# A change to a kernel

A Trainium2 kernel in raw Bass. Each change is traced through the code before it is run; then its result is given, and at the end why.

## The inputs

From the reference program:

~~~python
kernel_name = 'mk_gnn_preln_d1_gnn_r8_954763'
_drawn_inputs = setup_inputs
def setup_inputs(seed: int=0):
    np.random.seed(seed)
    _w = jnp.asarray
    def _rec_inputs():
        import jax
        import jax.numpy as jnp
        _gk = jax.random.key(seed)
        x = -0.000202 + 1 * jax.random.normal(jax.random.fold_in(_gk, 1), (12500, 128), jnp.float32)
        src = jax.random.randint(jax.random.fold_in(_gk, 2), (400000,), 0, 12500, jnp.int32)
        dst = jax.random.randint(jax.random.fold_in(_gk, 3), (400000,), 0, 12500, jnp.int32)
        _o = jnp.argsort(dst, stable=True)
        src = src[_o]
        dst = dst[_o]
        return (x, src, dst)
    x, src, dst = _rec_inputs()
    def _L0_gnn_setup():
        import jax, jax.numpy as jnp
        import numpy as np
        N_NODES = 6250
        N_EDGES = 100000
        DIM = 128
        BN_EPS = 1e-05
        key = jax.random.key(seed)
        ks = jax.random.split(key, 12)
        d = DIM
        s = 1.0 / np.sqrt(d)
        x = jax.random.normal(ks[0], (N_NODES, d), dtype=jnp.float32)
        edge_index = jax.random.randint(ks[1], (2, N_EDGES), 0, N_NODES, dtype=jnp.int64)
        W_msg = jax.random.uniform(ks[2], (d, d), jnp.float32, -s, s)
        b_msg = jax.random.uniform(ks[3], (d,), jnp.float32, -s, s)
        sa = 1.0 / np.sqrt(2 * d)
        W_att = jax.random.uniform(ks[4], (2 * d, 1), jnp.float32, -sa, sa)
        b_att = jax.random.uniform(ks[5], (1,), jnp.float32, -sa, sa)
        W_ih = jax.random.uniform(ks[6], (3 * d, d), jnp.float32, -s, s)
        b_ih = jax.random.uniform(ks[7], (3 * d,), jnp.float32, -s, s)
        W_hh = jax.random.uniform(ks[8], (3 * d, d), jnp.float32, -s, s)
        b_hh = jax.random.uniform(ks[9], (3 * d,), jnp.float32, -s, s)
        gamma = jnp.ones((d,), jnp.float32)
        beta = jnp.zeros((d,), jnp.float32)
        return {'x': x, 'edge_index': edge_index, 'W_msg': W_msg, 'b_msg': b_msg, 'W_att': W_att, 'b_att': b_att, 'W_ih': W_ih, 'b_ih': b_ih, 'W_hh': W_hh, 'b_hh': b_hh, 'gamma': gamma, 'beta': beta}
    _L0_gnn_all = _L0_gnn_setup()
    _L0_gnn_in = {k: v for k, v in _L0_gnn_all.items() if k in ('W_msg', 'b_msg', 'W_att', 'b_att', 'W_ih', 'b_ih', 'W_hh', 'b_hh', 'gamma', 'beta')}
    del _L0_gnn_all
    return {'x': x, 'src': src, 'dst': dst, 'L0_gnn_W_msg': _L0_gnn_in['W_msg'], 'L0_gnn_b_msg': _L0_gnn_in['b_msg'], 'L0_gnn_W_att': _L0_gnn_in['W_att'], 'L0_gnn_b_att': _L0_gnn_in['b_att'], 'L0_gnn_W_ih': _L0_gnn_in['W_ih'], 'L0_gnn_b_ih': _L0_gnn_in['b_ih'], 'L0_gnn_W_hh': _L0_gnn_in['W_hh'], 'L0_gnn_b_hh': _L0_gnn_in['b_hh'], 'L0_gnn_gamma': _L0_gnn_in['gamma'], 'L0_gnn_beta': _L0_gnn_in['beta']}
def setup_inputs(seed=0):
    import zlib
    import numpy as np
    out = dict(_drawn_inputs(seed))
    spreads = {'L0_gnn_gamma': (1.0, 0.2), 'L0_gnn_beta': (0.0, 0.1)}
    factors = {'L0_gnn_b_ih': 4.688, 'L0_gnn_b_hh': 4.889}
    for name, (base, spread) in spreads.items():
        noise = np.random.default_rng([zlib.crc32(name.encode()), seed]).standard_normal(out[name].shape)
        drawn = base * np.exp(spread * noise) if base else spread * noise
        out[name] = jnp.asarray(drawn.astype(out[name].dtype))
    for name, factor in factors.items():
        out[name] = (out[name] * factor).astype(out[name].dtype)
    return out
~~~

## The kernel

This version passes the check below. Parts that the changes do not touch are left out, as marked.

~~~python
from contextlib import ExitStack
import concourse.bass as bass
from concourse import mybir
F32 = mybir.dt.float32
BF16 = mybir.dt.bfloat16
I32 = mybir.dt.int32
U32 = mybir.dt.uint32
ALU = mybir.AluOpType
ACT = mybir.ActivationFunctionType
AX_X = mybir.AxisListType.X
ENGINE = mybir.EngineType
P = 128
CHUNK = 512
TPC = CHUNK // P
EPS = 1e-5
BLOCKS = 52
UNITS = BLOCKS + 1
STEPS_U = 40
SET = 40
GROUP = 10
GROUPS_S = SET // GROUP
SPARSE = 1480
SETS = SPARSE // SET
GROUPS = SPARSE // GROUP
LAST_TILES = 10
WIN = 64
PAIR = 2
PAIRS_B = P // PAIR
BATCH = 8
BEATS = PAIRS_B // BATCH
PER_BEAT = STEPS_U // BEATS
PARTS = 36
PARTS_AT = 3
DENSE_AT = 7
SET_LAG = 2
GRU_AT = (2, 10, 18, 26, 33)
RZ_AT = (8, 16, 23, 32, 39)
U_AT = (10, 18, 25, 34, 40)
N_AT = (13, 21, 28, 37, 43)
NEW_AT = (15, 23, 30, 39, 45)
NEW_BACK_AT = 22
ROWS_RING = 10
GATES_RING = 8
GATES_EARLY = 8
ZEROED = 384
STEP = 128
BOUNDED = "node ids: 0 to the number of nodes by their definition, then held at the first dense node"
def first_tile(u):
    return (SPARSE - LAST_TILES) * u // BLOCKS if u <= BLOCKS else SPARSE
def tiles_before(u, s):
    n = first_tile(u + 1) - first_tile(u)
    return first_tile(u) + (min(s, n) if u == BLOCKS else s * n // STEPS_U)
def tile_at(u, s):
    t = tiles_before(u, s)
    return t if tiles_before(u, s + 1) > t else None
def groups_before(u, s):
    if u == BLOCKS and s > LAST_TILES + SET_LAG:
        return GROUPS
    return GROUPS_S * (max(0, tiles_before(u, s) - SET_LAG) // SET)
def scattered_at(t):
    k, i = t // SET, t % SET
    if k == 0 or i > 3:
        return (t,)
    return ((), (), (t - 2, t - 1), (t - 1, t))[i]
def groups_needed(j):
    return min(GROUPS, 16 * (j // 5) + (6, 9, 12, 15, 18)[j % 5])
def gru_jobs(steps):
    jobs, at, gathered = [], {}, 0
    for u in range(UNITS):
        for slot, s in enumerate(GRU_AT):
            if slot in ((4,) if u == BLOCKS else (1, 3)):
                continue
            ready = sum(1 for j in range(gathered, steps) if groups_needed(j) <= groups_before(u, s))
            if slot == 0 and u >= 2:
                job = ("dense", u - 2)
            elif slot and ready >= (2 if slot == 2 and u < BLOCKS else 1):
                job = ("gather", gathered)
                gathered += 1
            else:
                continue
            at[u, slot] = len(jobs)
            jobs.append(job)
    jobs.append(("dense", BLOCKS - 1))
    jobs += [("gather", j) for j in range(gathered, steps)]
    return jobs, at
def dense_at(u, s):
    return (u + 1, s - DENSE_AT) if s >= DENSE_AT else (u, s + STEPS_U - DENSE_AT)
def slices_of(part, total):
    return range(part * total // PARTS, (part + 1) * total // PARTS)
def up(n, m):
    return -(-n // m) * m
def tiles_of(width):
    return [(j, min(P, width - j * P)) for j in range(-(-width // P))]
def wait_reuse(engine, semaphore, times):
    if not (isinstance(times, int) and times <= 0):
        engine.wait_ge(semaphore, times)
def gnn_program(nc, x, src, dst, W_msg, b_msg, W_att, b_att, W_ih, b_ih, W_hh, b_hh, gamma, beta, out):
    NODES, D = x.shape
    EDGES = src.shape[0]
    assert D == P and EDGES % P == 0
    TILES = EDGES // P
    ROW = D + 1
    WIDE = D + 2
    HI = -(-NODES // P)
    CHUNKS = -(-NODES // CHUNK)
    LAST = NODES - (CHUNKS - 1) * CHUNK
    D0 = NODES - BLOCKS * P
    GEDGES = GROUP * P
    GROWS = GROUPS // 2
    STEPS = -(-D0 // STEP)
    LAST_STEP = D0 - (STEPS - 1) * STEP
    KEYS = 2 * HI
    QCOLS = -(-BLOCKS * PAIRS_B // P)
    QHALF = -(-QCOLS // 2)
    HALVES = (range(0, QHALF), range(QHALF, QCOLS))
    TURNS = -(-QHALF // 4)
    TURNED = 12 + 2 * TURNS
    ALL_TURNED = TURNED + 2 * TURNS
    QTILES = QCOLS * P
    COARSE = next(r for r in range(P, 0, -1) if TILES % r == 0)
    FINE = TILES // COARSE
    JOBS, JOB_AT = gru_jobs(STEPS)
    B_FIRST = up(D0 + P, CHUNK) // P
# ... lines 124 to 128 left out
    table = nc.dram_tensor("node_table", (NODES, ROW), F32, kind="Internal").ap()
    hT_dram = nc.dram_tensor("hT_spill", (P, NODES), F32, kind="Internal").ap()
    b_dram = nc.dram_tensor("dst_scores", (HI * P,), F32, kind="Internal").ap()
    idx_dram = nc.dram_tensor("sparse_src", (P, SPARSE), U32, kind="Internal").ap()
    rel_dram = nc.dram_tensor("sparse_dst", (P, SPARSE), F32, kind="Internal").ap()
    lo_dram = nc.dram_tensor("dense_lo", (P, QTILES), BF16, kind="Internal").ap()
    key_dram = nc.dram_tensor("dense_key", (P, 2 * QTILES), BF16, kind="Internal").ap()
    hn_dram = nc.dram_tensor("dense_new", (P, BLOCKS * P), F32, kind="Internal").ap()
    slow_agg = nc.dram_tensor("slow_agg", (NODES, D), F32, kind="Internal").ap()
    b_row = b_dram.rearrange("(o n) -> o n", o=1)
    b_col = b_dram.rearrange("(n o) -> n o", o=1)
    def width_of(c):
        return LAST if c == CHUNKS - 1 else CHUNK
    with ExitStack() as ctx:
        def sb(name, shape, dt=F32):
            return ctx.enter_context(nc.sbuf_tensor(name, shape, dt))
        def sem(name):
            return ctx.enter_context(nc.semaphore(name))
        def sems(name, n):
            return [sem(f"{name}{i}") for i in range(n)]
        AGG_W = up(D0 + WIN, 4)
        A_W = HI * P
        A1_AT, A0_AT = AGG_W, AGG_W + A_W
        M_AT = A0_AT + A_W
        big = sb("big", [P, M_AT + HI * WIDE])
        def part(at, width, rows=P):
            return big[0:rows, at:at + width]
        agg = part(0, AGG_W)
        LN_AT, KEY_AT = (A0_AT, A1_AT) if BLOCKS % 2 else (A1_AT, A0_AT)
# ... lines 158 to 160 left out
        def place(width, rows=P):
            spot[0] += width
            return part(spot[0] - width, width, rows)
# ... lines 164 to 203 left out
        X_AT = up(NODES, P)
        x_again = part(X_AT, HI * P).rearrange("p (t d) -> p t d", d=P)
        X_EARLY = (A0_AT - X_AT) // CHUNK
        X_DMAS = CHUNKS - 1 + len(tiles_of(LAST))
# ... lines 208 to 223 left out
        s_h = place(P)
        ones_end = place(P)
        ident_end = place(P)
        small = sb("small", [P, 12])
        eps, b_rz, gamma_c, beta_c = small[:, 0:1], small[:, 1:3], small[:, 3:4], small[:, 4:5]
        bad_row, bn_mv, bn = small[:, 5:6], small[:, 6:8], small[:, 8:12]
        ones = sb("ones", [P, P])[:, :]
        ident = sb("ident", [P, P])[:, :]
        lane = sb("lane", [P, WIN])
        lane_lo = sb("lane_lo", [P, P, 2], BF16)
        lane_key = sb("lane_key", [P, KEYS], BF16)
        gates = sb("gates", [P, 6, P])
        b_gates = sb("b_gates", [P, 6])
        group_at = sb("group_at", [1, GROUPS], I32)
        bad = sb("bad", [P, 6])
        bad_all = sb("bad_all", [1, 1], I32)
        set_idx = sb("set_idx", [P, 2, SET], U32)
        set_rel = sb("set_rel", [P, 2, SET])
        set_lo = sb("set_lo", [P, 2, PAIRS_B], BF16)
        set_key = sb("set_key", [P, 2, 2 * PAIRS_B], BF16)
        set_score = sb("set_score", [P, 2, P])
        set_win = sb("set_win", [P, 2, GROUPS_S, WIN])
        row_ring = sb("row_ring", [P, ROWS_RING, ROW])
        gate_ring = sb("gate_ring", [P, GATES_RING, WIN])
        lo_hot = sb("lo_hot", [P, 2, BATCH // 2, P, 2], BF16)
        key_hot = sb("key_hot", [P, 2, BATCH, HI, 2], BF16)
        h_blk = sb("h_blk", [P, 2, P])
        n_blk = sb("n_blk", [P, P])
        z_blk = sb("z_blk", [P, P])
        agg_blk = sb("agg_blk", [P, P])
        bn_all = sb("bn_all", [P, BLOCKS + STEPS, 6])
        ps = ctx.enter_context(nc.psum_tensor("ps", [P, 8, 512], F32))
        AM_BANK, SP_BANK, LANE_BANK, GRU_BANK = 4, 5, 6, 7
        def ps_rows(b, j):
            return ps[:, 2 + 2 * b + j // 2, (j % 2) * 256:(j % 2) * 256 + WIDE]
        def ps_pairs(q, j):
            return ps[:, 2 * (q % 2) + j // 2, (j % 2) * 256:(j % 2) * 256 + KEYS].rearrange("p (h w) -> p h w", w=2)
        def ps_quad(q):
            return ps[:, 2 * (q % 2):2 * (q % 2) + 2, :].rearrange("p b (t k) -> p (b t) k", t=2)[:, :, 0:KEYS].rearrange(
                "p t (h w) -> p h t w", w=2)
        def ps_window(g):
            return ps[:, SP_BANK, (g % GROUPS_S) * WIN:(g % GROUPS_S + 1) * WIN]
        ps_lane_lo = ps[:, LANE_BANK, 0:P]
        ps_lane_key = ps[:, LANE_BANK, P:P + HI]
        def turn_bank(e):
            return 6 + e % 2 if e < 11 else e % 2 if e < TURNED else (AM_BANK, GRU_BANK)[e % 2]
        def gru_sums(w):
            return [ps[:, GRU_BANK, g * P:g * P + w] for g in range(4)]
        table_consts = sem("table_consts")
        gru_consts = sem("gru_consts")
        ones_made = sem("ones_made")
        consts_made = sem("consts_made")
# ... lines 276 to 310 left out
        bad_summed = sem("bad_summed")
        bad_known = sem("bad_known")
        bases_made = sem("bases_made")
        b_rz_made = sem("b_rz_made")
        agg_zeroed = sem("agg_zeroed")
        set_loaded = sems("set_loaded", 2)
        keys_loaded = sems("keys_loaded", 2)
        score_loaded = sems("score_loaded", 2)
        lanes_kept = sem("lanes_kept")
        gathered = sems("gathered", ROWS_RING)
        gates_ready = sem("gates_ready")
        masks_ready = sem("masks_ready")
        tiles_summed = sem("tiles_summed")
        groups_added = sem("groups_added")
        hots_ready = sem("hots_ready")
        pairs_built = sem("pairs_built")
        pairs_kept = sem("pairs_kept")
        gates_dense = sem("gates_dense")
        block_parts = sem("block_parts")
# ... lines 330 to 372 left out
        def if_slow(eng, engine):
            eng.wait_ge(bad_known, 1)
            _, (total,) = nc.values_load_multi_w_load_instructions(
                bad_all[0:1, 0:1], engines=[engine], min_val=0, max_val=EDGES,
                skip_runtime_bounds_check_because="a count of windows: 0 to their number")
            register = eng.alloc_register(f"slow_{engine.name}")
            eng.reg_mov(register, total)
            return eng.If_ne(register, 0)
        def group_bases(first, n, engine):
            _, values = nc.values_load_multi_w_load_instructions(
                group_at[0:1, bass.ds(first, n)], engines=[engine], min_val=0, max_val=D0,
                skip_runtime_bounds_check_because=BOUNDED)
            return list(values)
        def set_ready(engine, k):
            engine.wait_ge(set_loaded[k % 2], 16 * (2 + GROUPS_S) * (k // 2 + 1))
        def keys_ready(engine, b):
            engine.wait_ge(keys_loaded[b % 2], 32 * (b // 2 + 1))
        def nodes_of(k):
            kind, i = JOBS[k]
            return (D0 + i * P, P) if kind == "dense" else (i * STEP, min(STEP, D0 - i * STEP))
        def entry_of(k):
            kind, i = JOBS[k]
            return i if kind == "dense" else BLOCKS + i
        def new_at(k):
            kind, i = JOBS[k]
            at, w = nodes_of(k)
            return h_blk[:, k % 2, :] if kind == "dense" and i < BLOCKS - 2 else part(at, w)
        def job_at(u, s, steps):
            for slot, step in enumerate(steps):
                v = u - (step // STEPS_U)
                if s == step % STEPS_U and (v, slot) in JOB_AT:
                    return JOB_AT[v, slot]
            return None
        def all_slow_tiles(eng, slow_tile):
            slow_tile(0, 0)
            slow_tile(0, 1)
            with eng.Fori(1, TILES // 2) as q:
                slow_tile(q, 0)
                slow_tile(q, 1)
            slow_tile(TILES // 2, 0)
        block = ctx.enter_context(nc.Block())
        @block.sync
        def _(sp):
            def load_x(c):
                wait_reuse(sp, z_done, c - 3)
                if width_of(c) == CHUNK:
                    sp.dma_start(xbuf[:, c % 4, :, :], x[c * CHUNK:(c + 1) * CHUNK, :].rearrange("(t p) d -> p t d", p=P)
                                 ).then_inc(x_loaded[c % 4], 16)
                else:
                    for j, n in tiles_of(LAST):
                        sp.dma_start(xbuf[0:n, c % 4, j, :], x[c * CHUNK + j * P:c * CHUNK + j * P + n, :]
                                     ).then_inc(x_loaded[c % 4], 16)
            def store_h(c):
                sp.wait_ge(h_done, c + 1)
                sp.dma_start(hT_dram[:, c * CHUNK:c * CHUNK + width_of(c)], hbuf[:, c % 2, 0:width_of(c)]
                             ).then_inc(h_stored[c % 2], 16)
            def store_rows(c):
                sp.wait_ge(rows_done, c + 1)
                if width_of(c) == CHUNK:
                    sp.dma_start(table[c * CHUNK:(c + 1) * CHUNK, :].rearrange("(t p) d -> p t d", p=P),
                                 m_all[:, c * TPC:(c + 1) * TPC, 0:ROW]).then_inc(table_stored, 16)
                else:
                    for j, n in tiles_of(LAST):
                        sp.dma_start(table[c * CHUNK + j * P:c * CHUNK + j * P + n, :],
                                     m_all[0:n, c * TPC + j, 0:ROW]).then_inc(table_stored, 16)
            def store_scores(half):
                rows = (slice(0, B_FIRST), slice(B_FIRST, HI))[half]
                sp.wait_ge(edges_kept, 11 + half)
                sp.dma_start(b_dram.rearrange("(h p) -> h p", p=P)[rows, :], b_turned[half]
                             ).then_inc(scores_stored[half], 16)
            def store_dense(half):
                q = HALVES[half]
                sp.wait_ge(edges_kept, (TURNED, ALL_TURNED)[half])
                sp.dma_start(lo_dram[:, q[0] * P:(q[-1] + 1) * P], lo_out[half].bitcast(BF16)[:, 0:len(q) * P]
                             ).then_inc(dense_stored[half], 16)
                sp.dma_start(key_dram[:, 2 * q[0] * P:2 * (q[-1] + 1) * P], key_out[half].bitcast(BF16)[:, 0:2 * len(q) * P]
                             ).then_inc(dense_stored[half], 16)
            def load_set(k):
                sp.dma_start(set_idx[:, k % 2, :], idx_dram[:, k * SET:(k + 1) * SET]).then_inc(set_loaded[k % 2], 16)
                sp.dma_start(set_rel[:, k % 2, :], rel_dram[:, k * SET:(k + 1) * SET]).then_inc(set_loaded[k % 2], 16)
                for g, base in enumerate(group_bases(k * GROUPS_S, GROUPS_S, ENGINE.SP)):
                    sp.dma_start(set_win[:, k % 2, g, :], b_row[:, bass.ds(base, WIN)].broadcast_to((P, WIN))
                                 ).then_inc(set_loaded[k % 2], 16)
            def load_keys(b):
                sp.dma_start(set_lo[:, b % 2, :], lo_dram[:, b * PAIRS_B:(b + 1) * PAIRS_B]).then_inc(keys_loaded[b % 2], 16)
                sp.dma_start(set_key[:, b % 2, :], key_dram[:, 2 * b * PAIRS_B:2 * (b + 1) * PAIRS_B]
                             ).then_inc(keys_loaded[b % 2], 16)
            def load_score(b):
                sp.dma_start(set_score[:, b % 2, :], b_row[:, D0 + b * P:D0 + (b + 1) * P].broadcast_to((P, P))
                             ).then_inc(score_loaded[b % 2], 16)
            def load_h(k):
                at, w = nodes_of(k)
                sp.dma_start(h_blk[:, k % 2, 0:w], hT_dram[:, at:at + w]).then_inc(h_loaded[k % 2], 16)
            def after_new(k):
                kind, b = JOBS[k]
                sp.wait_ge(new_done, k + 1)
                if kind == "dense" and b < BLOCKS - 2:
                    sp.dma_start(hn_dram[:, b * P:(b + 1) * P], h_blk[:, k % 2, :]).then_inc(new_stored, 16)
                    sp.wait_ge(new_stored, 16 * (b + 1))
                if k + 2 < len(JOBS):
                    load_h(k + 2)
# ... lines 474 to 516 left out
            def x_rows(c):
                return x[c * CHUNK:(c + 1) * CHUNK, :].rearrange("(p t) d -> p t d", t=TPC)
            def load_x_again(c):
                if width_of(c) == CHUNK:
                    sp.dma_start(x_again[:, c * TPC:(c + 1) * TPC, :], x_rows(c)).then_inc(x_back, 16)
                else:
                    for j, n in tiles_of(LAST):
                        sp.dma_start(x_again[0:n, c * TPC + j, :], x[c * CHUNK + j * P:c * CHUNK + j * P + n, :]
                                     ).then_inc(x_back, 16)
            def free_part(b, end):
                h = -(-(end - (LN_AT, KEY_AT)[b % 2]) // P)
                return next(i for i in range(PARTS) if slices_of(i, HI).stop >= h)
            def x_parts(b, s):
                chunks = range(X_EARLY) if b == BLOCKS - 2 else range(X_EARLY, CHUNKS)
                return [c for c in chunks if free_part(b, X_AT + (c + 1) * CHUNK) + PARTS_AT == s]
            for u in range(UNITS):
# ... lines 533 to 538 left out
                for s in range(STEPS_U):
                    t = tile_at(u, s)
                    if t is not None and t % SET == 0 and t and t // SET + 1 < SETS:
                        sp.wait_ge(tiles_summed, t)
                        load_set(t // SET + 1)
                    k = job_at(u, s, NEW_AT)
                    if k is not None:
                        after_new(k)
                    if u == BLOCKS - 1 and s == NEW_BACK_AT:
                        sp.wait_ge(block_parts, PARTS * (BLOCKS - 2) + free_part(BLOCKS - 2, D0 + (BLOCKS - 2) * P) + 1)
                        sp.dma_start(part(D0 + P, (BLOCKS - 3) * P), hn_dram[:, P:(BLOCKS - 2) * P]).then_inc(new_back, 16)
                    for c in x_parts(u - 1, s) if u >= BLOCKS - 1 else ():
                        sp.wait_ge(block_parts, PARTS * (u - 1) + s - PARTS_AT + 1)
                        load_x_again(c)
                    if u == BLOCKS and s == LAST_TILES + SET_LAG + 1:
                        sp.wait_ge(groups_added, GROUPS)
                        sp.dma_start(part(D0, P), hn_dram[:, 0:P]).then_inc(new_back, 16)
            with if_slow(sp, ENGINE.SP):
                sp.wait_ge(new_back, 32)
                sp.wait_ge(new_done, len(JOBS))
                sp.wait_ge(slow_zeroed, 1)
                for t in range(HI):
                    n = min(P, NODES - t * P)
                    sp.dma_start(slow_agg[t * P:t * P + n, :], s_zero[0:n, :]).then_inc(slow_cleared, 16)
                sp.wait_ge(slow_cleared, 16 * HI)
                def slow_tile(q, par):
                    t = 2 * q + par
                    wait_reuse(sp, slow_scattered[1 - par], (q + par) * 16)
                    sp.sem_inc(waits_passed, 1)
                    sp.dma_start(s_edge_i[:, 0:1], src[bass.ds(t * P, P)].rearrange("(e o) -> e o", o=1)
                                 ).then_inc(slow_src[par], 16)
                    sp.dma_start(s_edge_i[:, 1:2], dst[bass.ds(t * P, P)].rearrange("(e o) -> e o", o=1)
                                 ).then_inc(slow_dst[par], 16)
                    sp.dma_start(s_dstrow_i, dst[bass.ds(t * P, P)].rearrange("(o e) -> o e", o=1).broadcast_to((P, P))
                                 ).then_inc(slow_dsts[par], 16)
# ... lines 574 to 576 left out
                def slow_step(k, at, w, dense):
                    wait_reuse(sp, slow_new, k)
                    sp.sem_inc(waits_passed, 1)
                    if dense is not None:
                        wait_reuse(sp, slow_stored, dense * 16)
                        sp.sem_inc(waits_passed, 1)
                    sp.dma_start(s_nodes[0:w, :], slow_agg[bass.ds(at, w), :]).then_inc(slow_nodes, 16)
                    sp.dma_start(s_h[:, 0:w], hT_dram[:, bass.ds(at, w)]).then_inc(slow_nodes, 16)
                    if dense is not None:
                        sp.wait_ge(slow_new, k + 1)
                        sp.sem_inc(waits_passed, 1)
                        sp.dma_start(hn_dram[:, bass.ds(dense * P, P)], s_h).then_inc(slow_stored, 16)
# ... lines 589 to 607 left out
            sp.wait_ge(o_stored, 16 * (CHUNKS - 1 + len(tiles_of(LAST))))
        @block.gpsimd
        def _(pool):
            nc.gpsimd.memset(ones, 1.0).then_inc(ones_made, 1)
            nc.gpsimd.memset(eps[:, :], EPS).then_inc(consts_made, 1)
            nc.gpsimd.memset(b_table[:, D:ROW], 0.0).then_inc(consts_made, 1)
            nc.gpsimd.memset(bad[:, :], 0.0).then_inc(consts_made, 1)
            nc.gpsimd.iota(q_at, [[PAIR * P, QCOLS]], base=D0, channel_multiplier=PAIR,
                           allow_small_or_imprecise_dtypes=True).then_inc(consts_made, 1)
            nc.gpsimd.iota(lane[:, :], [[1, WIN]], base=0, channel_multiplier=0,
                           allow_small_or_imprecise_dtypes=True).then_inc(consts_made, 1)
            nc.gpsimd.iota(lane_lo[:, :, :], [[1, P], [0, 2]], base=0, channel_multiplier=0,
                           allow_small_or_imprecise_dtypes=True).then_inc(consts_made, 1)
            nc.gpsimd.iota(lane_key[:, :], [[1, KEYS]], base=0, channel_multiplier=0,
                           allow_small_or_imprecise_dtypes=True).then_inc(consts_made, 1)
            nc.gpsimd.memset(m_all[:, HI - 1, :], 0.0).then_inc(consts_made, 1)
            nc.gpsimd.memset(agg[:, 0:ZEROED], 0.0).then_inc(consts_made, 1)
            pool.wait_ge(ones_made, 1)
            nc.gpsimd.affine_select(out=ident, in_=ones, compare_op=ALU.is_equal, fill=0.0, base=0,
                                    pattern=[[1, P]], channel_multiplier=-1).then_inc(consts_made, 1)
            nc.gpsimd.memset(row_next, float(NODES)).then_inc(q_line_made, 1)
            nc.gpsimd.iota(starts[:, FINE:FINE + 1], [[0, 1]], base=0, channel_multiplier=FINE,
                           allow_small_or_imprecise_dtypes=True).then_inc(q_line_made, 1)
            nc.gpsimd.iota(q_line, [[PAIR, QCOLS * P]], base=D0, channel_multiplier=0,
                           allow_small_or_imprecise_dtypes=True).then_inc(q_line_made, 1)
            def found(c):
                return bass.IndirectOffsetOnAxis(ap=q_idx.bitcast(U32)[:, c:c + 1], axis=0)
            def half_of(buffers, half, width):
                n = len(HALVES[half])
                return buffers[half].bitcast(I32)[:, 0:n * width].rearrange("p (c e) -> p c e", e=width)
            by_tile = dst.rearrange("(t e) -> t e", e=P)
            for half in range(2):
                rows = half_of(wins, half, P)
                pool.wait_ge(tiles_found, half + 1)
                for i, c in enumerate(HALVES[half]):
                    nc.gpsimd.indirect_dma_start(rows[:, i, :], None, by_tile, found(c)).then_inc(tile_gathered[half], 16)
            for half in range(2):
                pool.wait_ge(tile_gathered[half], 16 * len(HALVES[half]))
# ... lines 646 to 651 left out
            for t in range(SPARSE):
                if t % SET == 0:
                    set_ready(pool, t // SET)
                wait_reuse(pool, tiles_summed, t + 1 - ROWS_RING)
                nc.gpsimd.indirect_dma_start(
                    row_ring[:, t % ROWS_RING, :], None, table,
                    bass.IndirectOffsetOnAxis(ap=set_idx[:, t // SET % 2, t % SET:t % SET + 1], axis=0)
                ).then_inc(gathered[t % ROWS_RING], 16)
            pool.wait_ge(block_parts, PARTS * BLOCKS)
            nc.gpsimd.memset(ones_end, 1.0).then_inc(ident_made, 1)
            pool.wait_ge(ident_made, 1)
            nc.gpsimd.affine_select(out=ident_end, in_=ones_end, compare_op=ALU.is_equal, fill=0.0, base=0,
                                    pattern=[[1, P]], channel_multiplier=-1).then_inc(ident_made, 1)
            with if_slow(pool, ENGINE.Pool):
                pool.wait_ge(slow_cleared, 16 * HI)
                def slow_tile(q, par):
                    def edge(i):
                        return bass.IndirectOffsetOnAxis(ap=s_idx[:, i:i + 1], axis=0)
                    pool.wait_ge(slow_idx, 2 * q + (par + 1))
                    pool.sem_inc(waits_passed, 1)
                    nc.gpsimd.indirect_dma_start(s_row, None, table, edge(0)).then_inc(slow_rows[par], 16)
                    nc.gpsimd.indirect_dma_start(s_score, None, b_col, edge(1)).then_inc(slow_scores[par], 16)
                    nc.gpsimd.indirect_dma_start(s_agg, None, slow_agg, edge(1)).then_inc(slow_aggs[par], 16)
                    pool.wait_ge(slow_made, 2 * q + (par + 1))
                    pool.sem_inc(waits_passed, 1)
                    nc.gpsimd.indirect_dma_start(slow_agg, edge(1), s_new, None).then_inc(slow_scattered[par], 16)
                all_slow_tiles(pool, slow_tile)
        @block.scalar
        def _(act):
# ... lines 681 to 704 left out
            def cast_lo(half):
                act.wait_ge(lo_made, half + 1)
                cols = slice(0, len(HALVES[half]) * P)
                nc.scalar.copy(near[half][:, cols], near[half].bitcast(I32)[:, cols]).then_inc(lo_cast, 1)
# ... lines 709 to 760 left out
            def gate(t):
                wait_reuse(act, tiles_summed, t + 1 - GATES_RING)
                if t % SET == 0:
                    set_ready(act, t // SET)
                act.wait_ge(gathered[t % ROWS_RING], 16 * (t // ROWS_RING + 1))
                nc.scalar.activation(gate_ring[:, t % GATES_RING, :], set_win[:, t // SET % 2, t % SET // GROUP, :], ACT.Sigmoid,
                                     bias=row_ring[:, t % ROWS_RING, D:ROW]).then_inc(gates_ready, 1)
            def dense_gate(b, h):
                return nc.scalar.activation(a_buf[b % 2][:, h, :], set_score[:, b % 2, :], ACT.Sigmoid, bias=m_all[:, h, D:ROW])
            def gru_rz(k, w):
                act.wait_ge(gru_summed, k + 1)
                wait_reuse(act, new_done, k)
                nc.scalar.activation(n_blk[:, 0:w], gru_sums(w)[0], ACT.Sigmoid, bias=b_rz[:, 0:1])
                nc.scalar.activation(z_blk[:, 0:w], gru_sums(w)[1], ACT.Sigmoid, bias=b_rz[:, 1:2]).then_inc(rz_done, 1)
            def gru_n(k, w):
                act.wait_ge(u_done, k + 1)
                nc.scalar.activation(n_blk[:, 0:w], n_blk[:, 0:w], ACT.Tanh, bias=b_gates[:, 2:3]).then_inc(n_done, 1)
# ... lines 778 to 820 left out
                def slow_tile(q, par):
                    act.wait_ge(slow_rows[par], q * 16 + 16)
                    act.wait_ge(slow_scores[par], q * 16 + 16)
                    nc.scalar.activation(s_att, s_row[:, D:ROW], ACT.Sigmoid, bias=s_score).then_inc(slow_att, 1)
                all_slow_tiles(act, slow_tile)
                def slow_step(k, w):
                    act.wait_ge(slow_sums, k + 1)
                    nc.scalar.activation(n_blk[:, 0:w], gru_sums(w)[0], ACT.Sigmoid, bias=b_rz[:, 0:1])
                    nc.scalar.activation(z_blk[:, 0:w], gru_sums(w)[1], ACT.Sigmoid, bias=b_rz[:, 1:2]
                                         ).then_inc(slow_rz, 1)
                    act.wait_ge(slow_u, k + 1)
                    nc.scalar.activation(n_blk[:, 0:w], n_blk[:, 0:w], ACT.Tanh, bias=b_gates[:, 2:3]).then_inc(slow_n, 1)
# ... lines 833 to 848 left out
        def _(dve):
            made = [0]
            def link(ins):
                made[0] += 1
                ins.then_inc(line, 1)
                dve.wait_ge(line, made[0])
            def at(row, width):
                return row.unsqueeze(2).broadcast_to((P, row.shape[1], width))
            def cols_of(half):
                return slice(HALVES[half][0], HALVES[half][-1] + 1)
            def grid(buffer, half, width):
                n = len(HALVES[half])
                return buffer[:, 0:n * width].rearrange("p (c e) -> p c e", e=width)
            def find_starts():
                dve.wait_ge(starts_loaded, 64)
                dve.wait_ge(q_line_made, 3)
                nc.vector.tensor_copy(starts[:, 0:FINE], dst_tiles.rearrange("r (f e) -> r f e", e=P)[:, :, 0])
                link(nc.vector.tensor_copy(row_first, dst_tiles[:, 0:1]))
                nc.vector.memset(row_first[0:1, :], -1.0)
                link(nc.vector.tensor_copy(row_next[0:COARSE - 1, :], next_i[0:COARSE - 1, :]))
            def count_below(half, rows, width):
                cols, below = cols_of(half), grid(cmps, half, width)
                link(nc.vector.tensor_tensor(below, grid(rows.bitcast(I32), half, width), at(q_at[:, cols], width), ALU.is_lt))
                link(nc.vector.tensor_reduce(q_cnt[:, cols], below, AX_X, ALU.add))
                return cols
# ... lines 874 to 887 left out
            def find_firsts(half):
                dve.wait_ge(tile_gathered[half], 16 * len(HALVES[half]))
                cols = count_below(half, wins[half], P)
                link(nc.vector.scalar_tensor_tensor(out=q_first[:, cols], in0=q_tile[:, cols], scalar=float(P),
                                                    in1=q_cnt[:, cols], op0=ALU.mult, op1=ALU.add))
                nc.vector.tensor_scalar(q_idx.bitcast(U32)[:, cols], q_first[:, cols], float(EDGES - P), None, ALU.min
                                        ).then_inc(firsts_found, 1)
            def make_keys(half):
# ... lines 896 to 911 left out
                nc.vector.scalar_tensor_tensor(out=window, in0=window, scalar=200.0, in1=cmps[:, 0:n],
                                               op0=ALU.mult, op1=ALU.add).then_inc(key_made, 1)
                dve.wait_ge(key_made, half + 1)
            def sparse_windows():
# ... lines 916 to 993 left out
            dve.wait_ge(gru_consts, 16 * 10)
            nc.vector.tensor_tensor(b_rz[:, :], b_gates[:, 0:2], b_gates[:, 3:5], ALU.add).then_inc(b_rz_made, 1)
            make_keys(0)
            make_keys(1)
            dve.wait_ge(line, made[0])
            nc.vector.tensor_reduce(bad_row[:, :], bad[:, :], AX_X, ALU.add).then_inc(bad_counted, 1)
            def lo_hots(b, batch):
                first = batch * BATCH
                nc.vector.tensor_tensor(
                    lo_hot[:, batch % 2, :, :, :], ps_lane_lo.bitcast(BF16).rearrange("p (l w) -> p l w", w=2).unsqueeze(1).broadcast_to(
                        (P, BATCH // 2, P, 2)),
                    set_lo[:, b % 2, first:first + BATCH].rearrange("p (j w) -> p j w", w=2).unsqueeze(2).broadcast_to(
                        (P, BATCH // 2, P, 2)), ALU.is_equal)
            def key_hots(b, batch):
                first = 2 * batch * BATCH
                nc.vector.tensor_tensor(
                    key_hot[:, batch % 2, :, :, :],
                    ps_lane_key.bitcast(BF16).rearrange("p (h w) -> p h w", w=2).unsqueeze(1).broadcast_to(
                        (P, BATCH, HI, 2)),
                    set_key[:, b % 2, first:first + 2 * BATCH].rearrange("p (j w) -> p j w", w=2).unsqueeze(2).broadcast_to(
                        (P, BATCH, HI, 2)), ALU.is_equal).then_inc(hots_ready, 1)
            def next_batch(u, beat):
                b, batch = (u, beat + 1) if beat + 1 < BEATS else (u + 1, 0)
                return (b, batch) if b < BLOCKS else None
            def mask(t):
                dve.wait_ge(gates_ready, t + 1)
                hot = gate_ring[:, t % GATES_RING, :]
                nc.vector.scalar_tensor_tensor(out=hot, in0=lane[:, :], scalar=set_rel[:, t // SET % 2, t % SET:t % SET + 1],
                                               in1=hot, op0=ALU.is_equal, op1=ALU.mult).then_inc(masks_ready, 1)
            def add_group(g, base):
                if g % GROUPS_S == 0:
                    dve.wait_ge(tiles_summed, (g // GROUPS_S + 1) * SET)
                wait_reuse(dve, groups_added, g)
                window = agg[:, bass.ds(base, WIN)]
                nc.vector.tensor_tensor(window, ps_window(g), window, ALU.add).then_inc(groups_added, 1)
            def set_bases(k):
                return group_bases(k * GROUPS_S, GROUPS_S, ENGINE.DVE)
            def add_set(k, bases):
                for i, base in enumerate(bases):
                    add_group(k * GROUPS_S + i, base)
            def keep_pairs(b, q):
                if q == 0:
                    dve.wait_ge(gates_dense, b + 1)
                dve.wait_ge(pairs_built, b * (2 * BEATS) + (q + 1))
                a = a_buf[b % 2][:, :, q * BATCH:(q + 1) * BATCH].rearrange("p h (t w) -> p h t w", w=2)
                nc.vector.tensor_tensor(a, ps_quad(q), a, ALU.mult).then_inc(pairs_kept, 1)
            def keep_block(b):
                dve.wait_ge(block_parts, b * PARTS + PARTS)
                if ("dense", b - 1) in JOBS:
                    dve.wait_ge(gru_summed, JOBS.index(("dense", b - 1)) + 1)
                nc.vector.tensor_copy(agg_blk[:, :], ps[:, AM_BANK, 0:P]).then_inc(block_kept, 1)
            def gru_u(k, w):
                dve.wait_ge(rz_done, k + 1)
                t = n_blk[:, 0:w]
                nc.vector.scalar_tensor_tensor(out=t, in0=gru_sums(w)[3], scalar=b_gates[:, 5:6], in1=t,
                                               op0=ALU.add, op1=ALU.mult).then_inc(gru_line, 1)
                dve.wait_ge(gru_line, k * 4 + 1)
                nc.vector.tensor_tensor(t, gru_sums(w)[2], t, ALU.add).then_inc(u_done, 1)
            def gru_new(k, w, new, entry):
                dve.wait_ge(n_done, k + 1)
                h = h_blk[:, k % 2, 0:w]
                nc.vector.tensor_tensor(h, h, n_blk[:, 0:w], ALU.subtract).then_inc(gru_line, 1)
                dve.wait_ge(gru_line, k * 4 + 2)
                nc.vector.tensor_tensor(h, z_blk[:, 0:w], h, ALU.mult).then_inc(gru_line, 1)
                dve.wait_ge(gru_line, k * 4 + 3)
                nc.vector.tensor_tensor(new, n_blk[:, 0:w], h, ALU.add).then_inc(gru_line, 1)
                dve.wait_ge(gru_line, k * 4 + 4)
                nc.vector.bn_stats(bn_all[:, entry, :], new).then_inc(new_done, 1)
            dve.wait_ge(edges_kept, 11)
            nc.vector.tensor_copy(ps_lane_lo, lane_lo[:, :, :].rearrange("p l w -> p (l w)").bitcast(F32))
            nc.vector.tensor_copy(ps_lane_key, lane_key[:, :].bitcast(F32)).then_inc(lanes_kept, 1)
            keys_ready(dve, 0)
            dve.wait_ge(lanes_kept, 1)
            lo_hots(0, 0)
            key_hots(0, 0)
            bases = ()
            for u in range(UNITS):
                builds = u < BLOCKS
                for s in range(STEPS_U):
                    beat, i = s // PER_BEAT, s % PER_BEAT
                    t = tile_at(u, s)
                    if t is not None:
                        if t % SET == 0:
                            set_ready(dve, t // SET)
                        if t % SET == SET_LAG - 1 and t > SET:
                            add_set(t // SET - 1, bases)
                        mask(t)
                    if u == BLOCKS and s == LAST_TILES + SET_LAG:
                        add_set(SETS - 1, bases)
                    if s == 1 and u > 1:
                        keep_block(u - 2)
                    if i == 1 and beat and builds:
                        keep_pairs(u, 2 * beat - 1)
                    if s == 1 and u:
                        keep_pairs(u - 1, 2 * BEATS - 1)
                    if builds and i in (2, 3) and next_batch(u, beat):
                        b, batch = next_batch(u, beat)
                        if i == 2:
# ... lines 1092 to 1125 left out
            with if_slow(dve, ENGINE.DVE):
                nc.vector.memset(s_zero, 0.0).then_inc(slow_zeroed, 1)
                def slow_tile(q, par):
# ... lines 1129 to 1140 left out
                    dve.wait_ge(slow_aggs[par], q * 16 + 16)
                    nc.vector.tensor_tensor(s_new, ps[:, SP_BANK, 0:P], s_agg, ALU.add).then_inc(slow_made, 1)
                all_slow_tiles(dve, slow_tile)
                def slow_step(k, w, new, entry):
                    dve.wait_ge(slow_turned, k + 1)
                    nc.vector.tensor_copy(agg_blk[:, 0:w], ps[:, SP_BANK, 0:w]).then_inc(slow_kept, 1)
                    dve.wait_ge(slow_rz, k + 1)
                    t = n_blk[:, 0:w]
                    nc.vector.scalar_tensor_tensor(out=t, in0=gru_sums(w)[3], scalar=b_gates[:, 5:6], in1=t,
                                                   op0=ALU.add, op1=ALU.mult).then_inc(slow_line, 1)
                    dve.wait_ge(slow_line, k * 4 + (TILES + 1))
                    nc.vector.tensor_tensor(t, gru_sums(w)[2], t, ALU.add).then_inc(slow_u, 1)
                    dve.wait_ge(slow_n, k + 1)
                    nc.vector.tensor_tensor(s_h[:, 0:w], s_h[:, 0:w], t, ALU.subtract).then_inc(slow_line, 1)
                    dve.wait_ge(slow_line, k * 4 + (TILES + 2))
                    nc.vector.tensor_tensor(s_h[:, 0:w], z_blk[:, 0:w], s_h[:, 0:w], ALU.mult).then_inc(slow_line, 1)
                    dve.wait_ge(slow_line, k * 4 + (TILES + 3))
                    nc.vector.tensor_tensor(new, t, s_h[:, 0:w], ALU.add).then_inc(slow_line, 1)
                    dve.wait_ge(slow_line, k * 4 + (TILES + 4))
                    nc.vector.bn_stats(bn_all[:, bass.ds(entry, 1), :].rearrange("p o s -> p (o s)"), new
# ... lines 1161 to 1191 left out
        def _(pe):
# ... lines 1193 to 1221 left out
            def read_starts(half):
                pe.wait_ge(tile_hots, half + 1)
                for i in range(len(HALVES[half])):
                    last = nc.tensor.matmul(ps[:, 6 + half, i * (FINE + 1):(i + 1) * (FINE + 1)],
                                            near[half][0:COARSE, i * P:(i + 1) * P], starts, start=True, stop=True)
                last.then_inc(starts_read, 1)
# ... lines 1228 to 1253 left out
                    turn_edges(10)
            for e in range(11, TURNED):
                turn_edges(e)
            pe.wait_ge(b_rz_made, 1)
            pe.wait_ge(edges_kept, TURNED)
            def scatter(t):
                g = t // GROUP
                pe.wait_ge(masks_ready, t + 1)
                if t % SET == 0:
                    wait_reuse(pe, groups_added, g)
                nc.tensor.matmul(ps_window(g), row_ring[:, t % ROWS_RING, 0:D],
                                 gate_ring[:, t % GATES_RING, :], start=t % GROUP == 0, stop=t % GROUP == GROUP - 1
                                 ).then_inc(tiles_summed, 1)
            def build(b, q):
                batch = q // 2
                pe.wait_ge(hots_ready, b * BEATS + batch + 1)
                wait_reuse(pe, pairs_kept, b * (2 * BEATS) + (q - 1))
                for j in range(4):
                    t = 4 * (q % 2) + j
                    last = nc.tensor.matmul(ps_pairs(q, j), lo_hot[:, batch % 2, t // 2, :, t % 2], key_hot[:, batch % 2, t, :, :],
                                            start=True, stop=True)
                last.then_inc(pairs_built, 1)
            def block_part(b, h):
                return nc.tensor.matmul(ps[:, AM_BANK, 0:P], m_all[:, h, 0:D], a_buf[b % 2][:, h, :],
                                        start=h == 0, stop=h == HI - 1)
            def gru_sum(total, w, a, h):
                *rz_sums, i_n, h_n = total
                for g, both in enumerate(rz_sums):
                    nc.tensor.matmul(both, gates[:, 3 + g, :], h, start=True, stop=False)
                    nc.tensor.matmul(both, gates[:, g, :], a, start=False, stop=True)
                nc.tensor.matmul(h_n, gates[:, 5, :], h, start=True, stop=True)
                return nc.tensor.matmul(i_n, gates[:, 2, :], a, start=True, stop=True)
            def gru(k):
                kind, i = JOBS[k]
                at, w = nodes_of(k)
                pe.wait_ge(h_loaded[k % 2], 16 * (k // 2 + 1))
                wait_reuse(pe, u_done, k)
                if kind == "dense":
                    pe.wait_ge(block_kept, i + 1)
                    a = agg_blk[:, :]
                else:
                    pe.wait_ge(groups_added, groups_needed(i))
                    a = agg[:, at:at + w]
                gru_sum(gru_sums(w), w, a, h_blk[:, k % 2, 0:w]).then_inc(gru_summed, 1)
# ... lines 1298 to 1324 left out
            with if_slow(pe, ENGINE.PE):
                def slow_tile(q, par):
                    pe.wait_ge(slow_msg, 2 * q + (par + 1))
                    nc.tensor.matmul(ps[:, SP_BANK, 0:P], s_same, s_msg, start=True, stop=True).then_inc(slow_summed, 1)
                all_slow_tiles(pe, slow_tile)
                def slow_step(k, w):
                    pe.wait_ge(slow_nodes, 32 * k + 32)
                    nc.tensor.transpose(ps[:, SP_BANK, 0:w], s_nodes[0:w, :], ident_end[0:w, 0:w]).then_inc(slow_turned, 1)
                    pe.wait_ge(slow_kept, k + 1)
                    gru_sum(gru_sums(w), w, agg_blk[:, 0:w], s_h[:, 0:w]).then_inc(slow_sums, 1)
# ... lines 1335 to 1350 left out
_INS = ['x', 'src', 'dst', 'L0_gnn_W_msg', 'L0_gnn_b_msg', 'L0_gnn_W_att', 'L0_gnn_b_att', 'L0_gnn_W_ih',
        'L0_gnn_b_ih', 'L0_gnn_W_hh', 'L0_gnn_b_hh', 'L0_gnn_gamma', 'L0_gnn_beta']
def kernel(**inputs):
# ... lines 1354 to 1359 left out
    for name in _INS:
        a = _np.ascontiguousarray(inputs[name])
        arrays[f"in_{name}_dram"] = a
        args.append(nc.dram_tensor(f"in_{name}_dram", a.shape, _mybir.dt.from_np(a.dtype), kind="ExternalInput").ap())
    shape = inputs['x'].shape
    args.append(nc.dram_tensor("out_0_dram", shape, _mybir.dt.float32, kind="ExternalOutput").ap())
# ... lines 1366 to 1369 left out
~~~

## The check

Each version is built for the chip and then run in the instruction-level simulator with its race detector on. The run must end, and the outputs must be finite and agree with the reference within bounds. A version can fail by a data race, a semaphore race, a deadlock, NaN or inf, wrong values, a read of memory that it has not written, or a refusal by the build. The simulator fills memory that was never written with NaN and refuses most reads of bytes that still belong to an earlier tile. The race detector takes semaphore waits and drains, with what follows from them, as order. Queue order serves between TensorE's matmuls and transposes, except in the row-tile case below; on another engine it does not order a compute instruction's write after an earlier compute instruction's read, whatever the distance. It also counts as data races, when nothing orders them, two engines on one PSUM bank and 32-partition quadrant, reads included; two matmuls from different row tiles of one tiling mode into one bank and quadrant; and two Pool instructions in which different Q7 cores both read or both write the same 16 partitions, the cores being counted from each operand's start partition. A wait on an engine's compute instruction covers its earlier compute instructions. Most reads of SBUF or PSUM bytes last written under another tensor's name are refused, padding included.

## Change 1, to the kernel above

~~~diff
--- before.py
+++ after.py
@@ -33,6 +33,7 @@
 PARTS_AT = 3
 DENSE_AT = 7
 SET_LAG = 2
+ADDED_LAG = SET_LAG + GROUPS_S
 GRU_AT = (2, 10, 18, 26, 33)
 RZ_AT = (8, 16, 23, 32, 39)
 U_AT = (10, 18, 25, 34, 40)
@@ -54,14 +55,14 @@
     t = tiles_before(u, s)
     return t if tiles_before(u, s + 1) > t else None
 def groups_before(u, s):
-    if u == BLOCKS and s > LAST_TILES + SET_LAG:
+    if u == BLOCKS and s > LAST_TILES + ADDED_LAG:
         return GROUPS
-    return GROUPS_S * (max(0, tiles_before(u, s) - SET_LAG) // SET)
+    return GROUPS_S * (max(0, tiles_before(u, s) - ADDED_LAG) // SET)
 def scattered_at(t):
     k, i = t // SET, t % SET
-    if k == 0 or i > 3:
+    if k == 0 or i > 1:
         return (t,)
-    return ((), (), (t - 2, t - 1), (t - 1, t))[i]
+    return ((), (t - 1, t))[i]
 def groups_needed(j):
     return min(GROUPS, 16 * (j // 5) + (6, 9, 12, 15, 18)[j % 5])
 def gru_jobs(steps):
@@ -230,8 +231,10 @@
         ones = sb("ones", [P, P])[:, :]
         ident = sb("ident", [P, P])[:, :]
         lane = sb("lane", [P, WIN])
-        lane_lo = sb("lane_lo", [P, P, 2], BF16)
-        lane_key = sb("lane_key", [P, KEYS], BF16)
+        lanes = sb("lanes", [P, GROUPS_S * WIN])
+        lane_lo = lanes[:, 0:P].bitcast(BF16).rearrange("p (l w) -> p l w", w=2)
+        lane_key = lanes[:, P:P + HI].bitcast(BF16)
+        set_sums = lanes[:, :].rearrange("p (g n) -> p g n", n=WIN)
         gates = sb("gates", [P, 6, P])
         b_gates = sb("b_gates", [P, 6])
         group_at = sb("group_at", [1, GROUPS], I32)
@@ -263,6 +266,7 @@
                 "p t (h w) -> p h t w", w=2)
         def ps_window(g):
             return ps[:, SP_BANK, (g % GROUPS_S) * WIN:(g % GROUPS_S + 1) * WIN]
+        ps_lanes = ps[:, LANE_BANK, 0:P + HI]
         ps_lane_lo = ps[:, LANE_BANK, 0:P]
         ps_lane_key = ps[:, LANE_BANK, P:P + HI]
         def turn_bank(e):
@@ -317,6 +321,7 @@
         keys_loaded = sems("keys_loaded", 2)
         score_loaded = sems("score_loaded", 2)
         lanes_kept = sem("lanes_kept")
+        sums_kept = sem("sums_kept")
         gathered = sems("gathered", ROWS_RING)
         gates_ready = sem("gates_ready")
         masks_ready = sem("masks_ready")
@@ -550,7 +555,7 @@
                     for c in x_parts(u - 1, s) if u >= BLOCKS - 1 else ():
                         sp.wait_ge(block_parts, PARTS * (u - 1) + s - PARTS_AT + 1)
                         load_x_again(c)
-                    if u == BLOCKS and s == LAST_TILES + SET_LAG + 1:
+                    if u == BLOCKS and s == LAST_TILES + ADDED_LAG + 1:
                         sp.wait_ge(groups_added, GROUPS)
                         sp.dma_start(part(D0, P), hn_dram[:, 0:P]).then_inc(new_back, 16)
             with if_slow(sp, ENGINE.SP):
@@ -616,9 +621,9 @@
                            allow_small_or_imprecise_dtypes=True).then_inc(consts_made, 1)
             nc.gpsimd.iota(lane[:, :], [[1, WIN]], base=0, channel_multiplier=0,
                            allow_small_or_imprecise_dtypes=True).then_inc(consts_made, 1)
-            nc.gpsimd.iota(lane_lo[:, :, :], [[1, P], [0, 2]], base=0, channel_multiplier=0,
+            nc.gpsimd.iota(lane_lo, [[1, P], [0, 2]], base=0, channel_multiplier=0,
                            allow_small_or_imprecise_dtypes=True).then_inc(consts_made, 1)
-            nc.gpsimd.iota(lane_key[:, :], [[1, KEYS]], base=0, channel_multiplier=0,
+            nc.gpsimd.iota(lane_key, [[1, KEYS]], base=0, channel_multiplier=0,
                            allow_small_or_imprecise_dtypes=True).then_inc(consts_made, 1)
             nc.gpsimd.memset(m_all[:, HI - 1, :], 0.0).then_inc(consts_made, 1)
             nc.gpsimd.memset(agg[:, 0:ZEROED], 0.0).then_inc(consts_made, 1)
@@ -1021,16 +1026,16 @@
                 nc.vector.scalar_tensor_tensor(out=hot, in0=lane[:, :], scalar=set_rel[:, t // SET % 2, t % SET:t % SET + 1],
                                                in1=hot, op0=ALU.is_equal, op1=ALU.mult).then_inc(masks_ready, 1)
             def add_group(g, base):
-                if g % GROUPS_S == 0:
-                    dve.wait_ge(tiles_summed, (g // GROUPS_S + 1) * SET)
+                dve.wait_ge(sums_kept, g // GROUPS_S + 1)
                 wait_reuse(dve, groups_added, g)
                 window = agg[:, bass.ds(base, WIN)]
-                nc.vector.tensor_tensor(window, ps_window(g), window, ALU.add).then_inc(groups_added, 1)
+                nc.vector.tensor_tensor(window, set_sums[:, g % GROUPS_S, :], window, ALU.add).then_inc(groups_added, 1)
             def set_bases(k):
                 return group_bases(k * GROUPS_S, GROUPS_S, ENGINE.DVE)
-            def add_set(k, bases):
-                for i, base in enumerate(bases):
-                    add_group(k * GROUPS_S + i, base)
+            def keep_set(k):
+                dve.wait_ge(tiles_summed, (k + 1) * SET)
+                wait_reuse(dve, groups_added, k * GROUPS_S)
+                nc.vector.tensor_copy(lanes[:, :], ps[:, SP_BANK, 0:GROUPS_S * WIN]).then_inc(sums_kept, 1)
             def keep_pairs(b, q):
                 if q == 0:
                     dve.wait_ge(gates_dense, b + 1)
@@ -1060,8 +1065,7 @@
                 dve.wait_ge(gru_line, k * 4 + 4)
                 nc.vector.bn_stats(bn_all[:, entry, :], new).then_inc(new_done, 1)
             dve.wait_ge(edges_kept, 11)
-            nc.vector.tensor_copy(ps_lane_lo, lane_lo[:, :, :].rearrange("p l w -> p (l w)").bitcast(F32))
-            nc.vector.tensor_copy(ps_lane_key, lane_key[:, :].bitcast(F32)).then_inc(lanes_kept, 1)
+            nc.vector.tensor_copy(ps_lanes, lanes[:, 0:P + HI]).then_inc(lanes_kept, 1)
             keys_ready(dve, 0)
             dve.wait_ge(lanes_kept, 1)
             lo_hots(0, 0)
@@ -1076,10 +1080,15 @@
                         if t % SET == 0:
                             set_ready(dve, t // SET)
                         if t % SET == SET_LAG - 1 and t > SET:
-                            add_set(t // SET - 1, bases)
+                            keep_set(t // SET - 1)
                         mask(t)
+                        if t > SET and SET_LAG <= t % SET < ADDED_LAG:
+                            of = t % SET - SET_LAG
+                            add_group((t // SET - 1) * GROUPS_S + of, bases[of])
                     if u == BLOCKS and s == LAST_TILES + SET_LAG:
-                        add_set(SETS - 1, bases)
+                        keep_set(SETS - 1)
+                        for of, base in enumerate(bases):
+                            add_group((SETS - 1) * GROUPS_S + of, base)
                     if s == 1 and u > 1:
                         keep_block(u - 2)
                     if i == 1 and beat and builds:
@@ -1260,7 +1269,7 @@
                 g = t // GROUP
                 pe.wait_ge(masks_ready, t + 1)
                 if t % SET == 0:
-                    wait_reuse(pe, groups_added, g)
+                    wait_reuse(pe, sums_kept, t // SET)
                 nc.tensor.matmul(ps_window(g), row_ring[:, t % ROWS_RING, 0:D],
                                  gate_ring[:, t % GATES_RING, :], start=t % GROUP == 0, stop=t % GROUP == GROUP - 1
                                  ).then_inc(tiles_summed, 1)
~~~

### Trace

1. The diff, hunk by hunk.
 - Constants: `ADDED_LAG = SET_LAG + GROUPS_S` = 2 + 4 = 6.
 - `groups_before` uses 6 instead of 2. `scattered_at` delays only the first tile of a set.
 - SBUF: `lanes` [128, 256] F32 replaces `lane_lo` and `lane_key`, and `set_sums` views the same bytes.
 - PSUM: `ps_lanes` names columns 0..225 of bank 6. New semaphore: `sums_kept`.
 - SP: the `part(D0, P)` reload moves from step 13 to step 17 of the last unit.
 - Pool: the two iotas take the views.
 - DVE: `add_group` reads `set_sums`. `keep_set` copies bank 5 to `lanes`. One copy fills `ps_lanes`. Groups are added one per tile.
 - PE: `scatter` waits on `sums_kept` at a set's start.

2. Shapes of the views. HI = ceil(12500/128) = 98 and KEYS = 196. `lanes[:, 0:P]` is 128 words, so 256 BF16, rearranged to [128, 128, 2]. `lanes[:, P:P + HI]` is 98 words, so 196 BF16 = KEYS. 128 + 98 = 226 fits in 256. `set_sums` is 4 x 64 = 256. All shapes agree.

3. Space. `big` has AGG_W = 5908, two A_W of 12544 and 98 x 130 = 12740, so 43736 words = 174944 bytes.
 - The printed others sum as follows: small 48, ones and ident 1024, lane 256, lanes 1024, gates 3072, b_gates 24, group_at 592, bad and bad_all 28, set_idx and set_rel 640, set_lo 256, set_key 512, set_score 1024, set_win 2048, row_ring 5160, gate_ring 2048, lo_hot 4096, key_hot 6272, h_blk 1024, three blocks 1536, bn_all 98 x 24 = 2352.
 - The total is 207980 bytes against about 212992 (208 KiB in the Trainium skill's "SBUF — State Buffer"). Growth is 1024 - 512 - 392 = 120 bytes. Some 5012 bytes remain over the printed tensors, before padding.

4. Is any word of `lanes` read unwritten or under another name? The first printed read is `tensor_copy(ps_lanes, lanes[:, 0:P + HI])`, exactly the two iotas' bytes. Words 226..255 are first written by `keep_set(0)`, which fills all 256, and `set_sums` is read only after it. All views belong to the one tensor `lanes`. The iotas both start at partition 0 and write disjoint words, so each Q7 core keeps its own partitions. The DVE's wait on `consts_made` lies in left-out lines; the number of increments is unchanged.

5. Is the merged copy legal? Destination bank 6, 226 words = 904 bytes, one bank, 4-byte dtype. PSUM's write rule is met. `lanes_kept` still gets one increment, now from the only copy, and `dve.wait_ge(lanes_kept, 1)` precedes `lo_hots(0, 0)`. That wait also orders the read of `lanes` before `keep_set(0)` overwrites it. The hot builders afterwards read bank 6, not `lanes`. A further reader in the omitted code cannot be seen.

6. `keep_set` trips. The condition `t % SET == 1 and t > SET` fires at t = 41, 81, ..., 1441, giving k = 0..35. Then k = 36 comes at u = 52, s = 12. SETS = 37, so each set is kept once and `sums_kept` ends at 37.
 - Does t = 1441 exist as a step? first_tile(51) = 1441 and n = 29; s = 0 gives none, s = 1 gives 29*2//40 - 0 = 1, so tile 1441 is there.

7. PSUM bank 5, PE against DVE. `keep_set(k)` waits `tiles_summed` >= 40(k+1), so all matmuls of set k are done. PE's next write, `scatter(40(k+1))`, waits `wait_reuse(pe, sums_kept, t // SET)` = k+1. For t = 0 no wait is needed for sums. Removing PE's wait on `groups_added` is right because the adds no longer read PSUM. Bank 5 is closed on both sides, and the next set's whole-bank bit clear by `start` can only happen after the copy.

8. `lanes` as a single buffer on DVE. `add_group` waits `sums_kept` >= g//4 + 1 before reading. The next `keep_set(k)` waits `groups_added` >= 4k, which covers the four adds of set k-1 and so their reads. For k = 0 the wait is skipped, and step 5 covers the older reader. Consecutive adds are chained by `wait_reuse(dve, groups_added, g)`. No access relies on queue order.

9. Group counts. Set 0 is added at t = 42, 43, 44, 45 with of = 0..3, groups 0..3. A middle set, k = 17, is added at t = 722..725, groups 68..71. Set 35 goes at 1442..1445, groups 140..143; all lie in u = 51. Set 36 goes in a loop, groups 144..147. GROUPS = 148, so the totals meet.

10. Tile order on PE. `scattered_at(40)` is (), `scattered_at(41)` is (40, 41), `scattered_at(42)` is (42,). Each tile appears once and in order; for k = 0 every tile is (t,).
 - Could PE at 41 wait for something that waits for PE? It needs `masks_ready` 42 and `sums_kept` 1. DVE at 41 runs `keep_set(0)` (needing `tiles_summed` 40, issued by PE at tile 39's step) and then `mask(41)` before the step's pair and block work. `gate(41)` needs `tiles_summed` 34, and the row gather of 41 needs 32. No cycle appears. Later tiles have the same step-to-step dependency on their own mask.

11. Do the GRU jobs still match the adds? `groups_before` gives 4k once tiles_before >= 40k + 6, meaning tile 40k+5 has been processed, the one that adds group 4k-1. At u = 52, tiles_before reaches 1480 and gives 144; 148 only for s > 16, while the adds are issued at s = 12. The bound is conservative. `gru` still waits `groups_needed(i)`, so PE's reading of `agg` stays guarded. `gru_jobs` feeds SP, ACT, DVE and PE from the same lists, so any shifted job shifts everywhere.

12. SP's reload at s = 17 still waits `groups_added` 148. At s = 15 `after_new` comes first; it waits on `new_done`, whose chain does not wait for this reload in printed lines. `if_slow` later waits `new_back` 32 in either order. No cycle is found.

13. Operands of the new `add_group`: SBUF `set_sums`, SBUF `agg` window, output in place. Both inputs start at partition 0, so the different-quadrant hang of "VectorE: DVE Perf Modes" does not arise. `keep_set` has one PSUM input of 256 words within bank 5.

14. Do `bases` survive four more tiles? They are now read at tile offsets 2..5, formerly at 1. The call of `set_bases` lies in left-out lines 1092 to 1125. A renewal at offsets 1 to 4 would give late groups another set's bases; one elsewhere would not. Nothing printed decides it, so no fault is charged.

15. Forecast: no printed line yields a failure. The riskiest new access is the overwrite of the single `lanes` buffer by `keep_set`, closed by `wait_reuse(dve, groups_added, k * GROUPS_S)`, with `lanes_kept` closing its first trip. The remaining doubt is the unseen renewal of `bases`. A pass is expected.

Verdict before the run: it passes the check (chance of passing: 82 in 100).

### Result

The version passed the check. It also gave the right result on a Trainium2 chip.

## Why change 1 passed

A near version failed with a data race:

~~~text
RaceCondition: Single-core race (core 0)
WRITE(key_hot) without proper synchronization with prior op READ(key_hot) which is PE instruction #519, but this WRITE is only synchronized with PE instructions through #514.
Prior Instruction I-31183 :  PE Matmult wait:S[pairs_kept]>=24 out=[dt.float32@ps_set+1024:[[4096, 128], [1, 196]]] in=[dt.bfloat16@key_hot_set+784:[[3136, 128], [1, 196]], dt.bfloat16@lo_hot_set+512:[[2048, 128], [2, 128]]] start_tensor_calc=True stop_tensor_calc=True tile_size=(128, 128) tile_position=(0, 0) 
[cut]
~~~

From that version to this one:

~~~diff
--- before.py
+++ after.py
@@ -1084,10 +1084,10 @@
                         mask(t)
                         if t > SET and SET_LAG <= t % SET < ADDED_LAG:
-                            i = t % SET - SET_LAG
-                            add_group((t // SET - 1) * GROUPS_S + i, bases[i])
+                            of = t % SET - SET_LAG
+                            add_group((t // SET - 1) * GROUPS_S + of, bases[of])
                     if u == BLOCKS and s == LAST_TILES + SET_LAG:
                         keep_set(SETS - 1)
-                        for i, base in enumerate(bases):
-                            add_group((SETS - 1) * GROUPS_S + i, base)
+                        for of, base in enumerate(bases):
+                            add_group((SETS - 1) * GROUPS_S + of, base)
                     if s == 1 and u > 1:
                         keep_block(u - 2)
~~~

The unit loop already owns `i`: `beat, i = s // PER_BEAT, s % PER_BEAT`, with PER_BEAT 5. The new add block sits between that line and two of its readers, `if i == 1 and beat and builds:` and `if builds and i in (2, 3)`. Naming the set offset `of` leaves `i` intact.

The near version assigned `i = t % SET - SET_LAG` there. In unit 1 (28 tiles from 28), tiles 42 to 45 fall at steps 21, 22, 24 and 25, where `i` becomes 0, 1, 2 and 3 in place of 1, 2, 4 and 0. At step 25, beat 5, the branch therefore builds batch 6 one step before `keep_pairs(1, 9)` at step 26 waits for `pairs_built` 26.

The message fits. The reading matmul waits `pairs_kept` 24 = 16 + 9 - 1, so `build(1, 9)`, batch 4, slot 0; `key_hot_set+784` is 4 x 196, t = 4. The message does not name the write's batch; likely it is `key_hots(1, 6)`, also slot 0, whose call is left out. Deciding rule: the message and check require a wait before a DVE write over an earlier PE read. Here `keep_pairs`' wait supplies it, if its step comes first.

The trace in hindsight. The forecast was right. Steps 7 to 9 decided it: the bank 5, `lanes` and group-count handshakes recount correctly. The trace closed the buffer risks, but no step compared the name that the added block assigns with the `i` that steers `keep_pairs` and the hot builds, which is where the near version broke; step 10 checked only the tile and set waits.

Step 1's "Groups are added one per tile" is false for the last set: groups 144 to 147 are added together at step 12 of unit 52, as steps 9 and 11 say. The other numbers recount, 207980 bytes included.

Steps 3, 4 and 14 touched left-out lines. The passing result settles the space, the `consts_made` order and the renewal of `bases` for this input; the chip gave the right result too.

To carry over. When work is inserted into an unrolled Python loop that emits instructions, check every name it assigns against names read later in the same iteration: a reused step counter can move a write ahead of the wait that ordered it.
